# A change to a kernel

A Trainium2 kernel in raw Bass. Each change is traced through the code before it is run; then its result is given, and at the end why.

## The inputs

From the reference program:

~~~python
kernel_name = 'mk_flamingo_gated_d4_seqx_r8_8ba167'
~~~

The reference program's inputs, by name, type and shape:

~~~text
x: float32 [8, 100, 128]
ctx_1024: float32 [8, 1444, 128]
mask_1x1xSxS2_ik0: int32 [1, 1, 100, 1444]
mask_BxS2_bf1: bool [8, 1444]
g_xattn: float32 [4]
g_ffn: float32 [4]
L0_xattn_Wq: float32 [128, 128]
L0_xattn_bq: float32 [128]
L0_xattn_Wk: float32 [128, 128]
L0_xattn_bk: float32 [128]
L0_xattn_Wv: float32 [128, 128]
L0_xattn_bv: float32 [128]
L0_xattn_Wo: float32 [128, 128]
L0_xattn_bo: float32 [128]
L0_ffn_w_router: float32 [128]
L0_ffn_W1: float32 [128, 512]
L0_ffn_b1: float32 [512]
L0_ffn_W2: float32 [512, 128]
L0_ffn_b2: float32 [128]
L1_xattn_Wqkv: float32 [128, 384]
L1_xattn_bqkv: float32 [384]
L1_xattn_Wqkv_aux: float32 [128, 384]
L1_xattn_bqkv_aux: float32 [384]
L1_xattn_Wo: float32 [128, 128]
L1_xattn_bo: float32 [128]
L1_xattn_g: float32 [16]
L1_ffn_slot_init: float32 [64, 128]
L1_ffn_slot_scale: float32 [64, 1]
L1_ffn_w1: float32 [64, 256]
L1_ffn_b1: float32 [64]
L1_ffn_w2: float32 [64, 64]
L1_ffn_b2: float32 [64]
L1_ffn_gru_wih: float32 [384, 128]
L1_ffn_gru_whh: float32 [384, 128]
L1_ffn_gru_bih: float32 [384]
L1_ffn_gru_bhh: float32 [384]
L1_ffn_wv: float32 [128, 128]
L1_ffn_bv: float32 [128]
L1_ffn_wo: float32 [128, 128]
L1_ffn_bo: float32 [128]
L1_ffn_tau: float32 [1]
L2_xattn_ln_x_g: float32 [128]
L2_xattn_ln_x_b: float32 [128]
L2_xattn_ln_l_g: float32 [128]
L2_xattn_ln_l_b: float32 [128]
L2_xattn_qn_g: float32 [64]
L2_xattn_kn_g: float32 [64]
L2_xattn_Wq: float32 [128, 1024]
L2_xattn_Wkv: float32 [128, 2048]
L2_xattn_Wout: float32 [1024, 128]
L2_xattn_bout: float32 [128]
L2_ffn_W_fc: float32 [512, 128]
L2_ffn_ln_w: float32 [512]
L2_ffn_ln_b: float32 [512]
L2_ffn_W_proj: float32 [128, 512]
L3_xattn_Wq: float32 [128, 128]
L3_xattn_bq: float32 [128]
L3_xattn_Wk: float32 [128, 128]
L3_xattn_bk: float32 [128]
L3_xattn_Wv: float32 [128, 128]
L3_xattn_bv: float32 [128]
L3_ffn_uzman_embeddings: float32 [8, 128]
L3_ffn_W1: float32 [8, 128, 512]
L3_ffn_b1: float32 [8, 512]
L3_ffn_W2: float32 [8, 512, 128]
L3_ffn_b2: float32 [8, 128]
L3_ffn_onbellek_durumu: float32 [8]
~~~

## The kernel

This version passes the check below. Parts that the changes do not touch are left out, as marked.

~~~python
from contextlib import ExitStack
import numpy as np
import concourse.bass as bass
from concourse import mybir
F32 = mybir.dt.float32
BF16 = mybir.dt.bfloat16
I32 = mybir.dt.int32
U8 = mybir.dt.uint8
ALU = mybir.AluOpType
ACT = mybir.ActivationFunctionType
AX = mybir.AxisListType
B, T, D = 8, 100, 128
H = 16
S2 = 1444
NCH = 12
CK = 121
LAST = S2 - (NCH - 1) * CK
KQ = S2 // 4
# ... lines 19 to 23 left out
BT = B * T
BD = B * D
HALF = BT // 2
BANK = 512
LN_EPS = 1e-5
OFF = -1e30
# ... lines 30 to 36 stand in the diff
    with ctx:
        def sb(name, shape, dt=F32):
            return ctx.enter_context(nc.sbuf_tensor(name, shape, dt))
        sems = {}
        def sem(name):
            if name not in sems:
                sems[name] = ctx.enter_context(nc.semaphore(name))
            return sems[name]
        x = sb("x", [T, B, D])
        xn = sb("xn", [T, B, D])
        xnT = sb("xnT", [D, BT])
        wideA = sb("wideA", [T, B, D])
        wideB = sb("wideB", [T, B + 1, D])
        small = sb("small", [128, 64])
        stat = sb("stat", [128, 8, 32])
        gates = sb("gates", [128, 8])
        ident = sb("ident", [128, 128])
        identb = sb("identb", [128, 128], BF16)
        low_rows = sb("low_rows", [32, 1])
        before = sb("before", [T, T])
        ones = sb("ones", [128, 128])
        W = {}
        late = sb("late", [128, 6144])
# ... lines 60 to 71 left out
        head_gates = sb("head_gates", [128, 2, H])
        ctxT = sb("ctxT", [D, (NCH + 1) * D])
        ctxk = sb("ctxk", [128, NCH + 1, D])
# ... lines 75 to 87 left out
        kst_w, o = carve(0, [128, 8 * S2 // 2])
        own_kst_w, o = carve(o, [128, 8 * T // 2])
        kparts_w, o = carve(o, [128, 3 * S2 // 2])
        own_kparts_w, o = carve(o, [128, 3 * BT // 2])
        Vo_w, o = carve(o, [128, 2 * NCH * H * 9])
        own_Vo_w, o = carve(o, [128, H * 9])
# ... lines 94 to 117 left out
        qparts = qparts_w.bitcast(BF16).rearrange("p (a k) -> p a k", a=3)
# ... lines 119 to 121 left out
        maskb = maskw.bitcast(BF16).rearrange("p (c q) -> p c q", c=NCH)
# ... lines 123 to 125 left out
        mB = sb("mB", [128, 4 * GROUP])
        queries = [w.bitcast(BF16).rearrange("p (h q) -> p h q", h=8)
                   for w in (M[:, 0:8 * T], M[:, 8 * T:16 * T], mB[:, 0:8 * T])]
        xkT = sb("xkT", [D, S2 + T])
        qeff = sb("qeff", [D, H, T])
# ... lines 131 to 140 stand in the diff
        big3, o = carve(o, [128, 1024])
        g0, o = carve(o, [128, 512])
        g1, o = carve(o, [128, 512])
# ... lines 144 to 175 left out
        kmask = sb("kmask", [128, B, NCH], U8)
        block = ctx.enter_context(nc.Block())
        def bank(i, parts, cols):
            return psum[0:parts, i, 0:cols]
        def slot(s, parts, cols):
            return psum[0:parts, 2 * s:2 * s + 2, 0:cols]
# ... lines 182 to 234 left out
        def layer2_uses():
            order = [("norm", 0, "act")]
# ... lines 237 to 249 left out
        def attention_order(layer):
            order, unweighed = [], []
            def weigh():
                order.append(("own_" * unweighed[0][0].startswith("own") + "weigh",) + unweighed.pop(0)[1:] + (None,))
            def exp(kind, j, u):
                order.append((kind, j, u, "act"))
                unweighed.append((kind, j, u))
                if len(unweighed) > LAG:
# ... lines 258 to 267 stand in the diff
                    order += [("keys", 1, 0, "act"), ("keys", 1, 1, "act"), ("parts", 1, 0, None)]
            use("row", 0, 0, "dve")
            placed, taken = 0, layer + 1
            for j in range(B):
                for u in range(2 * NCH):
# ... lines 273 to 281 left out
                    if layer == 1 and u in (11, 12):
# ... lines 283 to 293 stand in the diff
                    if j > 0 and u == LAG:
# ... lines 295 to 302 left out
            for k in range(taken + 2):
                use("turned", B - 1, k, None)
                use("taken", B - 1, k, None)
# ... lines 306 to 341 stand in the diff
                             ).then_inc(sem("ctx_keys_loaded"), 16)
                sp.dma_start(ctxk[0:LAST, NCH - 1, :], A["ctx"][b, (NCH - 1) * CK:S2, :]
                             ).then_inc(sem("ctx_keys_loaded"), 16)
            def stack_keys(layer, b, half):
                k0, k1 = (0, 6 * CK) if half == 0 else (6 * CK, S2)
                for r, part in enumerate(KEY_PART):
# ... lines 348 to 358 stand in the diff
                                 ).then_inc(sem("a1_own_keys_stacked"), 16)
            def place_shift(layer, g, b):
                sp.wait_ge(sem(f"a{layer}_shift_ready_{g}"), b + 1)
                for par in range(2):
# ... lines 363 to 370 stand in the diff
                def filled(*use):
                    sp.wait_ge(ring.full, ring.full_count(*use))
# ... lines 373 to 389 stand in the diff
                place_shift(layer, 0, 0)
                for b in range(B):
# ... lines 392 to 396 left out
                    if b + 2 < B:
# ... lines 398 to 410 stand in the diff
            load_keys(0, stage)
            for name in LATE_WEIGHTS:
                load_weight(name, "late_loaded")
# ... lines 414 to 420 left out
            sp.dma_start(ctxT[:, 0:S2], A["ctxT"][0]).then_inc(sem("ctxT_loaded"), 16)
            sp.wait_ge(sem("stages_by_dve"), STEP["arena_free_for_experts"])
            sp.dma_start(w3a, A["e_W1"]).then_inc(sem("experts_loaded"), 16)
            sp.dma_start(w3b, A["e_W2"]).then_inc(sem("experts_loaded"), 16)
            with sp.Fori(1, B) as b:
                sp.wait_ge(sem("a3_scores"), b)
                sp.dma_start(ctxT[:, 0:S2], A["ctxT"][b]).then_inc(sem("ctxT_loaded"), 16)
# ... lines 428 to 430 left out
            sp.dma_start(ctxT[:, 0:S2], A["ctxT"][0]).then_inc(sem("ctxT_loaded"), 16)
# ... lines 432 to 439 stand in the diff
        def _(pe):
            def mm(o, l, r, start=True, stop=True, **k):
                return pe.matmul(o, l, r, start=start, stop=stop, skip_group_check=True, **k)
# ... lines 443 to 451 stand in the diff
            def project(first, w, ws, signal):
                for half in range(2):
                    m = mm(bank(first + half, ws, HALF), w, xnT[:, half * HALF:(half + 1) * HALF])
                m.then_inc(sem(signal), 1)
            def attention(layer):
# ... lines 457 to 471 left out
                def weigh(exp, at, b, u, start, stop):
# ... lines 473 to 476 left out
                    for par in range(2):
                        for t in range(4):
# ... lines 479 to 481 left out
                            m = mm(psum[32 * t:32 * t + 9, at, col:col + T],
                                   Vo[0:r, b % 2, c, h, :] if exp == "exp" else own_Vo[0:r, h, :],
                                   P3[0:r, d % PROBS, k:k + T], start=start and par == 0, stop=stop)
                    m.then_inc(sem(p + "probs_used"), 1)
                for kind, b, u, who in ORDER[layer]:
# ... lines 487 to 499 stand in the diff
                            m = mm(bank(2 * s + i, D, KQ), wk[:, :], ctxT[:, c0:c0 + KQ])
                        m.then_inc(ring.full, 1)
                    elif kind == "values":
                        for k, c in enumerate(range(8) if u == 0 else range(8, NCH)):
                            m = mm(bank(2 * s + k // 4, ROWS[c], BANK)[:, (k % 4) * D:(k % 4 + 1) * D],
                                   ctxT[:, c * CK:c * CK + ROWS[c]], wv[:, :])
# ... lines 506 to 512 stand in the diff
                        for i in range(2):
                            k0 = (2 * (u // H) + i) * KQ
                            m = mm(bank(2 * s + i, T, KQ), queries[b % 3][0:SHIFT, pair, par * T:(par + 1) * T],
                                   stacks[b % 2][0:SHIFT, pair, k0:k0 + KQ])
                        m.then_inc(ring.full, 1)
                    elif kind == "own_max":
                        if u == 0:
                            pe.wait_ge(sem(p + "own_keys_stacked"), 16 * 6 * (b + 1))
                        for k in range(8):
                            pair, par = 4 * u + k // 2, k % 2
# ... lines 523 to 525 left out
                    elif kind in ("row", "own_row"):
                        g = int(kind == "own_row")
                        pe.wait_ge(sem(p + f"max_ready_{g}"), b + 1)
# ... lines 529 to 534 stand in the diff
                        if u == 0:
                            pe.wait_ge(sem(p + "shift_placed_1"), 32 * (b + 1))
                        scores(s, T, own_keys_st, 0, (queries[b % 3], 4 * u), SHIFT + 8, None)
                    elif kind == "weigh":
                        if u == 0:
                            pe.wait_ge(ring.emptied["act"], ring.emptied_count("values", b, 1))
# ... lines 541 to 550 left out
                    elif kind == "turned":
                        at = 6 + b % 2
# ... lines 553 to 560 left out
                        elif u == G:
                            m = pe.transpose(bank(at, D, T), heads[:, :], ident[0:T, 0:T])
                        else:
# ... lines 564 to 573 stand in the diff
            project(2, wr_bc[:, :], T, "router_scores")
            for k in range(8):
# ... lines 576 to 578 left out
                mm(bank(4 + k % 4, 128, HALF), W["f0W1"][:, f * 128:(f + 1) * 128],
                   xnT[:, half * HALF:(half + 1) * HALF]).then_inc(sem("ffn0_hidden_psum"), 1)
# ... lines 581 to 586 left out
            m.then_inc(sem("ffn0_out"), 1)
# ... lines 588 to 594 left out
            pe.wait_ge(sem("stages_by_dve"), STEP["layer1_setup"])
# ... lines 596 to 599 left out
            pe.transpose(bank(3, D, NSLOT), g0[0:NSLOT, 0:D], ident[0:NSLOT, 0:NSLOT]).then_inc(sem("slots_by_pe"), 1)
            pe.wait_ge(sem("slots_by_dve"), STEP["slot_mean"])
            mm(bank(2, NSLOT, 1), W["f1w1b"][:, :], small[:, 8:9]).then_inc(sem("slots_by_pe"), 1)
# ... lines 603 to 649 left out
            def filled(m):
                m.then_inc(ring.full, 1)
# ... lines 652 to 665 left out
            def carry_queries(b):
# ... lines 667 to 672 left out
                pe.wait_ge(ring.emptied["act"], ring.emptied_count(b, "turned", 0))
# ... lines 674 to 701 left out
            pe.wait_ge(sem("stages_by_dve"), STEP["latents_ready"])
# ... lines 703 to 707 left out
            with pe.Fori(0, B) as b:
# ... lines 709 to 749 left out
                for c in range(13):
# ... lines 751 to 759 left out
                    for h in range(H):
                        at = 32 * (h % 4)
# ... lines 762 to 778 left out
            pe.wait_ge(sem("stages_by_dve"), STEP["ternary_sums"])
            mm(bank(2, 128, 2), ones[:, :], small[:, 16:18]).then_inc(sem("ternary_scale"), 1)
            turn_xn(5)
            pe.wait_ge(sem("stages_by_dve"), STEP["ternary_ready"])
# ... lines 783 to 809 left out
            pe.wait_ge(sem("stages_by_act"), STEP["q3T_ready"])
# ... lines 811 to 813 left out
            pe.wait_ge(sem("stages_by_dve"), STEP["layer3_setup"])
            def scores3(b):
                pe.wait_ge(sem("ctxT_loaded"), 32 * CTX_LOADS + 16 * b + 16)
# ... lines 817 to 839 left out
            pe.transpose(bank(2, D, E3), g0[0:E3, 0:D], ident[0:E3, 0:E3]).then_inc(sem("experts_by_pe"), 1)
# ... lines 841 to 844 left out
            def expert_hidden(e):
                for k in range(8):
# ... lines 847 to 850 left out
                    mm(bank(4 + q % 4, 128, HALF), w3a[:, e, f * 128:(f + 1) * 128],
                       xnT[:, half * HALF:(half + 1) * HALF]).then_inc(sem("f3_hidden_psum"), 1)
# ... lines 853 to 878 left out
        def _(act):
            own = [0]
            def link(i):
                own[0] += 1
                i.then_inc(sem("act_step"), 1)
                act.wait_ge(sem("act_step"), own[0])
# ... lines 885 to 890 left out
                take_roots(stat[0:T, 4, 0:8], stat[0:T, 3, 0:8])
# ... lines 892 to 918 stand in the diff
                        else:
                            act.copy(mask_rows[:, 8 * CK:S2], bank(2 * s, T, S2 - 8 * CK)).then_inc(ring.emptied["act"], 1)
                    elif kind == "keys":
# ... lines 922 to 925 left out
                        k0, k1 = u * 2 * KQ, (u + 1) * 2 * KQ
                        act.activation(kf[:, k0:k1].rearrange("p (a k) -> p a k", a=2), slot(s, D, KQ), ACT.Identity,
                                       bias=bk[:, 0:1])
                        act.activation(kparts[:, 0, k0:k1].rearrange("p (a k) -> p a k", a=2), slot(s, D, KQ),
                                       ACT.Identity, bias=bk[:, 0:1]).then_inc(ring.emptied["act"], 1)
# ... lines 931 to 936 stand in the diff
                                act.wait_ge(sem(p + "probs_used"), ring.probs("exp", b - 2, 2 * NCH - 1) + 1)
                            act.copy(Vo[0:CK, b % 2, 0:8, :, 0:8],
                                     slot(s, CK, BANK).rearrange("p a (c h d) -> p (a c) h d", h=H, d=HD)
                                     ).then_inc(ring.emptied["act"], 1)
                        else:
                            act.copy(Vo[0:CK, b % 2, 8:11, :, 0:8],
                                     bank(2 * s, CK, 3 * D).rearrange("p (c h d) -> p c h d", h=H, d=HD))
# ... lines 944 to 949 stand in the diff
                        if d >= PROBS:
# ... lines 951 to 957 stand in the diff
            act.activation(small[0:T, 0:8], stat[0:T, 0, 0:8], ACT.Exp, scale=-1.0).then_inc(sem("stages_by_act"), 1)
# ... lines 959 to 965 left out
            act.wait_ge(sem("stages_by_dve"), STEP["q1_split"])
            act.activation(qf.rearrange("p (a k) -> p a k", a=2), slot(2, D, HALF), ACT.Identity,
                           bias=W["bk1"][:, 0:1]).then_inc(sem("stages_by_act"), 1)
# ... lines 969 to 978 left out
            for half in range(2):
                act.activation(hid[0:NSLOT, 0, half * HALF:(half + 1) * HALF], bank(4 + half, NSLOT, HALF),
                               ACT.Gelu, bias=small[0:NSLOT, 10:11]).then_inc(sem("f1_hidden"), 1)
            act.wait_ge(sem("slots_by_dve"), STEP["logits_shifted"])
            act.activation(big2[0:T, 0:512], big2[0:T, 0:512], ACT.Exp).then_inc(sem("slots_by_act"), 1)
# ... lines 984 to 989 left out
            act.activation(g0[:, :], g0[:, :], ACT.Exp, scale=-1.0).then_inc(sem("slots_by_act"), 1)
            act.wait_ge(sem("slots_by_dve"), STEP["gate_z_sum"])
            act.activation(big3[:, 0:512], big3[:, 0:512], ACT.Exp, scale=-1.0).then_inc(sem("slots_by_act"), 1)
            act.wait_ge(sem("slots_by_dve"), STEP["gate_n_sum"])
            act.activation(g3[:, :], g3[:, :], ACT.Tanh).then_inc(sem("slots_by_act"), 1)
# ... lines 995 to 1003 left out
            act.wait_ge(sem("stages_by_dve"), STEP["latents_ready"])
# ... lines 1005 to 1009 left out
            def take_norms(b, r, c, at):
                act.wait_ge(sem("a2_squares_summed"), event(b, c))
                act.activation(n2[0:r, at, :], n2[0:r, at, :], ACT.Sqrt).then_inc(sem("a2_norms"), 1)
            def copy_context(b):
# ... lines 1014 to 1019 left out
                act.copy(xkT[:, 8 * CK:S2], bank(2 * s, D, S2 - 8 * CK)).then_inc(ring.emptied["act"], 1)
# ... lines 1021 to 1024 left out
            def carry(b):
                take_norms(b, T, 13, 0)
                act.wait_ge(ring.full, ring.full_count(b, "turned", 0))
                act.activation(xnT[:, :].rearrange(pair, a=2), slot(ring.slot_of("turned", 0), D, HALF), ACT.Copy,
                               scale=small[:, 30:31]).then_inc(ring.emptied["act"], 1)
# ... lines 1030 to 1034 left out
            def place_context():
                act.copy(ctxk[:, :, :], stage).then_inc(sem("a2_stage_copied"), 1)
            def copy_values(b):
                act.wait_ge(sem("a2_heads_by_pe"), 3 * b + 2)
                act.copy(xnT[:, :].rearrange(pair, a=2), slot(3, D, HALF)).then_inc(sem("a2_heads_by_act"), 1)
# ... lines 1040 to 1043 left out
            with act.Fori(0, B) as b:
# ... lines 1045 to 1070 left out
                for half in range(2):
                    act.wait_ge(ring.full, ring.full_count(b, "shift", half))
                    act.copy(mB[:, 2 * half * GROUP:(2 * half + 2) * GROUP].rearrange(pair, a=2),
                             slot(ring.slot_of("shift", half), 128, GROUP)).then_inc(ring.emptied["act"], 1)
# ... lines 1075 to 1112 left out
            act.activation(q3T[:, :].rearrange("p (a k) -> p a k", a=2), slot(1, D, HALF), ACT.Identity,
                           bias=W["bq3"][:, 0:1]).then_inc(sem("stages_by_act"), 1)
            act.wait_ge(sem("qe3_psum"), 1)
            act.copy(qe3[:, 0:BT].rearrange("p (a k) -> p a k", a=2), slot(0, D, HALF)).then_inc(sem("stages_by_act"), 1)
            with act.Fori(0, B) as b:
# ... lines 1118 to 1125 left out
                act.copy(AT3[:, :], bank(7, D, T)).then_inc(sem("a3_context_copied"), 1)
# ... lines 1127 to 1129 left out
            act.activation(small[0:E3, 40:41], small[0:E3, 40:41], ACT.Sqrt).then_inc(sem("norms_ready"), 1)
# ... lines 1131 to 1141 left out
            act.activation(g3[0:T, 0:64], g3[0:T, 0:64], ACT.Exp).then_inc(sem("experts_by_act"), 1)
# ... lines 1143 to 1148 left out
        def _(pool):
            def split_keys(layer, copied, count):
                p = f"a{layer}_"
                pool.wait_ge(*copied)
                pool.tensor_tensor(kr, kf, kparts[:, 0, :], ALU.subtract).then_inc(sem(p + "keys_rest"), 1)
# ... lines 1154 to 1161 stand in the diff
                    if kind == "own_row":
                        if b > 0:
                            pool.wait_ge(sem("a1_probs_used"), ring.probs("own_exp", b - 1, 1) + 1)
# ... lines 1165 to 1176 left out
        def _(dve):
            own = [0]
            def link(i):
                own[0] += 1
                i.then_inc(sem("dve_step"), 1)
                dve.wait_ge(sem("dve_step"), own[0])
# ... lines 1183 to 1202 left out
            def add_residual(psum_pair, gate):
                link(dve.scalar_tensor_tensor(
                    out=x[:, :, :].rearrange("p (a b) d -> p a (b d)", a=2), in0=psum_pair,
                    scalar=gates[0:T, gate:gate + 1],
# ... lines 1207 to 1227 stand in the diff
                link(dve.tensor_copy(parts[:, 1, :], rest))
                link(dve.tensor_tensor(parts[:, 2, :], rest, parts[:, 1, :], ALU.subtract))
            def prepare_later_layers():
                dve.wait_ge(sem("later_loaded"), LATER_LOADS)
                link(dve.tensor_copy(wr_bc[:, :], W["f0wr"][:, 0:1].broadcast_to([D, T])))
                dve.wait_ge(sem("stages_by_act"), STEP["head_gate_exp"])
                link(dve.tensor_scalar(head_gates[:, 0, :], head_gates[:, 0, :], 1.0, None, ALU.add))
                link(dve.reciprocal(head_gates[:, 0, :], head_gates[:, 0, :]))
                link(dve.tensor_scalar(head_gates[:, 1, :], head_gates[:, 0, :], -1.0, 1.0, ALU.mult, ALU.add))
                link(dve.tensor_scalar(small[:, 25:26], small[:, 24:25], 1.0, None, ALU.add))
                link(dve.reciprocal(small[:, 26:27], small[:, 25:26]))
                link(dve.tensor_tensor(small[:, 27:28], W["bva1"][:, :], W["bv1"][:, :], ALU.subtract))
                link(dve.scalar_tensor_tensor(out=bv1[:, :], in0=small[:, 27:28], scalar=small[:, 26:27],
                                              in1=W["bv1"][:, :], op0=ALU.mult, op1=ALU.add))
                link(dve.tensor_scalar(small[:, 30:31], W["gq2"][:, 0:1], W["gk2"][:, 0:1], DH ** -0.5, ALU.mult, ALU.mult))
                link(dve.tensor_scalar(kbias[:, :, :], kmask[:, :, :], 0, OFF, ALU.is_equal, ALU.mult))
            def attention(layer):
                ring = rings[layer]
                p = f"a{layer}_"
                G = layer + 1
# ... lines 1248 to 1256 stand in the diff
                    link(dve.tensor_copy(places[:, :, 1, :], places[:, :, 0, :]))
                    if layer == 0:
# ... lines 1259 to 1262 left out
                for kind, b, u, who in ORDER[layer]:
# ... lines 1264 to 1266 left out
                    if kind == "max":
                        n = maxes.index((kind, b, u))
                        top = tops[:, b % 2, u % H, u // H:u // H + 1]
                        if layer == 0:
                            if n == 0:
                                dve.wait_ge(ring.emptied["act"], ring.emptied_count("mask", 0, 1))
                            if n >= 2:
                                dve.wait_ge(ring.emptied["dve"], ring.emptied_count(*maxes[n - 2]))
                            k0 = u // H * 2 * KQ
# ... lines 1276 to 1292 left out
                    elif kind in ("row", "own_row"):
                        g = int(kind == "own_row")
                        link(dve.tensor_copy(high[:, :], bank(2 * s, 32, T)))
                        link(dve.scalar_tensor_tensor(out=hl[:, g, :], in0=high[:, :], scalar=low_rows[:, 0:1],
# ... lines 1297 to 1302 stand in the diff
                    elif kind == "own_sums":
                        dve.wait_ge(sem(p + "probs_used"), ring.probs("own_exp", b, 1) + 1)
                        dve.tensor_copy(own_summed[:, :], bank(6 + (b + 1) % 2, 128, GROUP)
                                        ).then_inc(sem(p + "own_sums_copied"), 1)
                    elif kind == "taken":
                        at = 6 + b % 2
                        dve.wait_ge(sem(p + "heads_by_pe"), b * nf + u + 1)
                        if u < G:
                            turned = bank(at, T, BANK).rearrange("p (h d) -> p h d", h=H)
# ... lines 1312 to 1326 left out
                link(dve.scalar_tensor_tensor(out=x[:, :, :], in0=attended[:, 0:BD].rearrange("p (b d) -> p b d", b=B),
                                              scalar=gates[0:T, layer:layer + 1], in1=x[:, :, :],
# ... lines 1329 to 1341 stand in the diff
            flat = wideA[:, :, :].rearrange("p b d -> p (b d)")
            sr = flat[:, 0:BT].rearrange("p (b t) -> p b t", b=B)
# ... lines 1344 to 1357 left out
            dve.wait_ge(sem("stages_by_act"), STEP["router_exp"])
# ... lines 1359 to 1363 left out
            dve.wait_ge(sem("ffn0_out"), 1)
            link(dve.tensor_tensor(wideA[:, :, :].rearrange("p (a b) d -> p a b d", a=2),
                                   slot(0, T, BANK).rearrange("p a (b d) -> p a b d", b=4),
                                   stat[0:T, 7, 0:8].rearrange("p (a b) -> p a b", a=2).unsqueeze(3)
# ... lines 1368 to 1375 stand in the diff
            split(qparts, qf, qr)
            dve.sem_inc(sem("stages_by_dve"), 1)
            dve.wait_ge(sem("stages_by_act"), STEP["k1_ready"])
# ... lines 1379 to 1381 left out
            dve.sem_inc(sem("stages_by_dve"), 1)
# ... lines 1383 to 1400 left out
            def scale(b, step):
# ... lines 1402 to 1421 left out
            dve.sem_inc(sem("stages_by_dve"), 1)
# ... lines 1423 to 1500 left out
            dve.sem_inc(sem("stages_by_dve"), 1)
# ... lines 1502 to 1631 left out
            dve.sem_inc(sem("stages_by_dve"), 1)
# ... lines 1633 to 1640 left out
            dve.sem_inc(sem("stages_by_dve"), 1)
# ... lines 1642 to 1663 left out
            dve.sem_inc(sem("stages_by_dve"), 1)
# ... lines 1665 to 1674 left out
            dve.wait_ge(sem("stages_by_act"), STEP["qe3_ready"])
            dve.sem_inc(sem("stages_by_dve"), 1)
# ... lines 1677 to 1690 left out
            dve.wait_ge(sem("stages_by_act"), STEP["qe3_ready"])
# ... lines 1692 to 1798 left out
            dve.sem_inc(sem("stages_by_dve"), 1)
def milestones(*names):
    return {name: i + 1 for i, name in enumerate(names)}
STEP = {}
# ... lines 1803 to 1816 left out
SHIFT = 16 * 6
# ... lines 1818 to 1820 left out
QUERY_PART = (0, 1, 2, 0, 1, 0)
# ... lines 1822 to 1824 left out
def kernel(**inputs):
# ... lines 1826 to 1925 left out
    arrays, A = {}, {}
    for name, a in p.items():
        a = np.ascontiguousarray(a)
        arrays["in_" + name] = a
        A[name] = nc.dram_tensor("in_" + name, a.shape, mybir.dt.from_np(a.dtype), kind="ExternalInput").ap()
# ... lines 1931 to 1934 left out
~~~

## The check

Each version is built for the chip and then run in the instruction-level simulator with its race detector on. The run must end, and the outputs must be finite and agree with the reference within bounds. A version can fail by a data race, a semaphore race, a deadlock, NaN or inf, wrong values, a read of memory that it has not written, or a refusal by the build. The simulator fills memory that was never written with NaN and refuses most reads of bytes that still belong to an earlier tile.

## Change 1, to the kernel above

~~~diff
--- before.py
+++ after.py
@@ -30,7 +30,8 @@
 GROUP = 4 * T
 ROWS = [CK] * (NCH - 1) + [LAST]
 LATE_WEIGHTS = ("q2", "kv2", "k2T", "out2", "f2fc", "f2proj")
-FIRST_WEIGHTS = ("q0", "k0", "v0", "o0", "bq0", "bk0", "bv0", "bo0")
+FIRST_KEYS, FIRST_QUERIES = ("k0", "bk0"), ("q0", "bq0")
+FIRST_WEIGHTS = ("v0", "o0", "bv0", "bo0")
 PAIR_OF_ONES = 1.0 + 0x3F80 / 2 ** 23
 def flamingo(nc, A, out):
     ctx = ExitStack()
@@ -131,10 +132,10 @@
         Psum = sb("Psum", [128, 4 * GROUP])
         kf = Psum[:, 0:S2]
         kr = qeff[:, :, :].rearrange("p h q -> p (h q)")[:, 0:S2]
-        qf = Psum[:, 0:BT]
-        qr = qeff[:, :, :].rearrange("p h q -> p (h q)")[:, 0:BT]
+        qf = xkT[:, 0:BT]
+        qr = mB[:, 8 * T:8 * T + BT]
         vs = lat[:, 0:B, :]
-        maski = Psum[:, 0:NCH * T]
+        maski = ctxk[:, :, :].rearrange("p c d -> p (c d)")[:, 0:NCH * T]
         hid, o = carve(0, [128, 4, BT])
         big1, o = carve(o, [128, 1024])
         big2, o = carve(o, [128, 1024])
@@ -258,10 +259,12 @@
                     weigh()
             def use(kind, j, u, who):
                 order.append((kind, j, u, who))
+            order += [("keys", 0, 0, "act"), ("keys", 0, 1, "act")]
+            if layer == 0:
+                order += [("queries", 0, 0, None)]
+            order += [("parts", 0, 0, None), ("values", 0, 0, "act"), ("values", 0, 1, "act")]
             if layer == 0:
                 order += [("mask", 0, 0, "act"), ("mask", 0, 1, "act")]
-            order += [("keys", 0, 0, "act"), ("keys", 0, 1, "act"), ("parts", 0, 0, None),
-                      ("values", 0, 0, "act"), ("values", 0, 1, "act")]
             for m in range(MAXES):
                 use("max", 0, m, "dve")
                 if m == 12:
@@ -283,11 +286,11 @@
                         exp("own_exp", j, u - 11)
                     if layer == 1 and u == 16:
                         use("own_sums", j, 0, None)
-                    if j + 1 < B and u in (3, 4):
-                        use("values", j + 1, u - 3, "act")
-                    if j + 2 < B and u in (7, 8):
-                        use("keys", j + 2, u - 7, "act")
-                    if j + 2 < B and u == 11:
+                    if j + 1 < B and u in (1, 2):
+                        use("values", j + 1, u - 1, "act")
+                    if j + 2 < B and u in (6, 7):
+                        use("keys", j + 2, u - 6, "act")
+                    if j + 2 < B and u == 10:
                         use("parts", j + 2, 0, None)
                     if j + 1 < B and u == 20:
                         use("row", j + 1, 0, "dve")
@@ -306,36 +309,50 @@
             return order
         ORDER = [attention_order(0), attention_order(1)]
         rings = [Ring("a0", 3, ORDER[0]), Ring("a1", 3, ORDER[1]), Uses("a2", *layer2_uses())]
+        def queue_queries(engine, layer, b):
+            for par in range(2):
+                for r, part in enumerate(QUERY_PART):
+                    engine.dma_start(queries[b % 3][16 * r + 8 * par:16 * r + 8 * par + 8, :, par * T:(par + 1) * T],
+                                     qparts[64 * par:64 * par + 64, part, b * T:(b + 1) * T]
+                                     ).then_inc(sem(f"a{layer}_queries_stacked_{b % 2}"), 16)
         @block.sync
         def _(sp):
-            sp.dma_start(x[:, :, :], A["x"].rearrange("b t d -> t b d")).then_inc(sem("first_loaded"), 16)
-            for tile, name in ((ident, "c_ident"), (identb, "c_identb"), (low_rows, "c_low_rows"),
-                               (before, "c_before"), (gates, "gates")):
-                sp.dma_start(tile[:, :], A[name]).then_inc(sem("first_loaded"), 16)
             def load_weight(name, signal):
                 t = W[name]
                 sl = tuple(slice(None) for _ in t.shape)
                 sp.dma_start(t[sl], A["w_" + name]).then_inc(sem(signal), 16)
-            for name in FIRST_WEIGHTS:
-                load_weight(name, "first_loaded")
+            def load_context(b):
+                sp.dma_start(ctxT[:, 0:S2], A["ctxT"][b]).then_inc(sem("ctxT_loaded"), 16)
+            sp.dma_start(x[:, :, :], A["x"].rearrange("b t d -> t b d")).then_inc(sem("x_loaded"), 16)
+            load_context(0)
+            for name in FIRST_KEYS:
+                load_weight(name, "key_weights_loaded")
+            sp.dma_start(ident[:, :], A["c_ident"]).then_inc(sem("query_weights_loaded"), 16)
+            for name in FIRST_QUERIES:
+                load_weight(name, "query_weights_loaded")
             sp.dma_start(maski.bitcast(I32).rearrange("p (c q) -> p c q", c=NCH)[0:CK, 0:NCH - 1, :],
                          A["mask0"][0:(NCH - 1) * CK, :].rearrange("(c p) q -> p c q", p=CK)
                          ).then_inc(sem("first_loaded"), 16)
             sp.dma_start(maski.bitcast(I32).rearrange("p (c q) -> p c q", c=NCH)[0:LAST, NCH - 1, :],
                          A["mask0"][(NCH - 1) * CK:S2, :]).then_inc(sem("first_loaded"), 16)
-            sp.dma_start(ctxT[:, 0:S2], A["ctxT"][0]).then_inc(sem("ctxT_loaded"), 16)
-            for name in W:
-                if name not in FIRST_WEIGHTS and name not in LATE_WEIGHTS:
+            for tile, name in ((identb, "c_identb"), (low_rows, "c_low_rows"), (before, "c_before"), (gates, "gates")):
+                sp.dma_start(tile[:, :], A[name]).then_inc(sem("first_loaded"), 16)
+            for name in FIRST_WEIGHTS:
+                load_weight(name, "first_loaded")
+            def load_later(part):
+                names = [name for name in W
+                         if name not in FIRST_KEYS + FIRST_QUERIES + FIRST_WEIGHTS + LATE_WEIGHTS]
+                for name in names[part::3]:
                     load_weight(name, "later_loaded")
-            sp.wait_ge(sem("stages_by_dve"), STEP["key_mask_cleared"])
-            with nc.allow_non_contiguous_dma(reason="a small mask, keys onto partitions"):
-                for bb in range(B):
-                    sp.dma_start(kmask[0:CK, bb, 0:NCH - 1],
-                                 A["mask2"][bb, 0:(NCH - 1) * CK].rearrange("(c p) -> p c", p=CK)
-                                 ).then_inc(sem("later_loaded"), 16)
-                    sp.dma_start(kmask[0:LAST, bb, NCH - 1:NCH],
-                                 A["mask2"][bb, (NCH - 1) * CK:S2].rearrange("(c p) -> p c", c=1)
-                                 ).then_inc(sem("later_loaded"), 16)
+            def load_key_masks(which):
+                with nc.allow_non_contiguous_dma(reason="a small mask, keys onto partitions"):
+                    for bb in which:
+                        sp.dma_start(kmask[0:CK, bb, 0:NCH - 1],
+                                     A["mask2"][bb, 0:(NCH - 1) * CK].rearrange("(c p) -> p c", p=CK)
+                                     ).then_inc(sem("later_loaded"), 16)
+                        sp.dma_start(kmask[0:LAST, bb, NCH - 1:NCH],
+                                     A["mask2"][bb, (NCH - 1) * CK:S2].rearrange("(c p) -> p c", c=1)
+                                     ).then_inc(sem("later_loaded"), 16)
             def load_keys(b, ctxk=ctxk):
                 sp.dma_start(ctxk[0:CK, 0:NCH - 1, :],
                              A["ctx"][b, 0:(NCH - 1) * CK, :].rearrange("(c p) d -> p c d", p=CK)
@@ -348,11 +365,7 @@
                     sp.dma_start(stacks[b % 2][16 * r:16 * r + 16, :, k0:k1], kparts[:, part, k0:k1]
                                  ).then_inc(sem(f"a{layer}_keys_stacked_{half}"), 16)
             def stack_queries(layer, b):
-                for par in range(2):
-                    for r, part in enumerate(QUERY_PART):
-                        sp.dma_start(queries[b % 3][16 * r + 8 * par:16 * r + 8 * par + 8, :, par * T:(par + 1) * T],
-                                     qparts[64 * par:64 * par + 64, part, b * T:(b + 1) * T]
-                                     ).then_inc(sem(f"a{layer}_queries_stacked"), 16)
+                queue_queries(sp, layer, b)
             def stack_own_keys(b):
                 for r, part in enumerate(KEY_PART):
                     sp.dma_start(own_keys_st[16 * r:16 * r + 16, :, :], own_kparts[:, part, b * T:(b + 1) * T]
@@ -363,8 +376,6 @@
                     row = SHIFT + 4 * g + 2 * par
                     sp.dma_start(queries[b % 3][row:row + 2, :, par * T:(par + 1) * T], hl[16 * par:16 * par + 16, g, :]
                                  ).then_inc(sem(f"a{layer}_shift_placed_{g}"), 16)
-            def load_context(b):
-                sp.dma_start(ctxT[:, 0:S2], A["ctxT"][b]).then_inc(sem("ctxT_loaded"), 16)
             for layer in (0, 1):
                 ring = rings[layer]
                 p = f"a{layer}_"
@@ -373,17 +384,16 @@
                 if layer == 1:
                     sp.wait_ge(rings[0].full, rings[0].full_count("values", B - 1, 1))
                     load_context(0)
-                sp.wait_ge(sem(p + "query_parts_ready"), 1)
-                stack_queries(layer, 0)
-                stack_queries(layer, 1)
-                if layer == 1:
+                    sp.wait_ge(sem(p + "query_parts_ready"), 1)
+                    stack_queries(layer, 0)
                     stack_own_keys(0)
-                sp.wait_ge(sem(p + "ones_set"), 1)
                 sp.wait_ge(sem(p + "keys_split"), 1)
                 for half in range(2):
                     stack_keys(layer, 0, half)
                 filled("values", 0, 1)
                 load_context(1)
+                sp.wait_ge(sem(p + "query_parts_ready"), 1)
+                stack_queries(layer, 1)
                 sp.wait_ge(sem(p + "keys_split"), 2)
                 stack_keys(layer, 1, 0)
                 stack_keys(layer, 1, 1)
@@ -398,13 +408,18 @@
                         filled("values", b + 1, 1)
                         load_context(b + 2)
                         stack_queries(layer, b + 2)
-                    if layer == 1 and b + 1 < B:
-                        filled("own_exp", b, 1)
-                        stack_own_keys(b + 1)
+                    if layer == 0 and b < 3:
+                        load_later(b)
+                    if layer == 0 and 3 <= b < 5:
+                        sp.wait_ge(sem("stages_by_dve"), STEP["key_mask_cleared"])
+                        load_key_masks(range(4 * b - 12, 4 * b - 8))
                     if b + 2 < B:
                         sp.wait_ge(sem(p + "keys_split"), b + 3)
                         filled("exp", b, NCH - 1)
                         stack_keys(layer, b + 2, 0)
+                    if layer == 1 and b + 1 < B:
+                        filled("own_exp", b, 1)
+                        stack_own_keys(b + 1)
                     if b + 1 < B:
                         place_shift(layer, 0, b + 1)
             sp.wait_ge(sem("stages_by_dve"), STEP["stage_cleared"])
@@ -432,8 +447,8 @@
             sp.wait_ge(sem("stages_by_dve"), STEP["y_ready"])
             sp.dma_start(out.rearrange("b t d -> t b d"), x[:, :, :]).then_inc(sem("y_stored"), 16)
             sp.wait_ge(sem("y_stored"), 16)
-        FIRST_LOADS = 16 * (1 + 5 + len(FIRST_WEIGHTS) + 2)
-        LATER_LOADS = 16 * (len(W) - len(FIRST_WEIGHTS) - len(LATE_WEIGHTS) + 2 * B)
+        FIRST_LOADS = 16 * (2 + 4 + len(FIRST_WEIGHTS))
+        LATER_LOADS = 16 * (len(W) - len(FIRST_KEYS + FIRST_QUERIES + FIRST_WEIGHTS) - len(LATE_WEIGHTS) + 2 * B)
         LATE_LOADS = 16 * len(LATE_WEIGHTS)
         CTX_LOADS = B
         @block.tensor
@@ -443,9 +458,10 @@
             def turn_xn(n):
                 pe.wait_ge(sem("xn_ready"), n + 1)
                 n = n if n < 4 else n - 1
+                at = 6 if n == 0 else 0
                 for half in range(2):
                     for i in range(4):
-                        m = pe.transpose(bank(half, D, BANK)[:, i * T:(i + 1) * T], xn[:, 4 * half + i, :],
+                        m = pe.transpose(bank(at + half, D, BANK)[:, i * T:(i + 1) * T], xn[:, 4 * half + i, :],
                                          ident[0:T, 0:T])
                     m.then_inc(sem("xnT_in_psum"), 1)
                 pe.wait_ge(sem("xnT_ready"), 2 * n + 2)
@@ -487,13 +503,23 @@
                     if who:
                         ring.before_fill(pe, kind, b, u)
                         s = ring.slot_of(kind, b, u)
-                    if kind == "mask":
+                    if kind == "queries":
+                        pe.wait_ge(sem("query_weights_loaded"), 16 * 3)
+                        turn_xn(0)
+                        project(4, W["q0"][:, :], D, "q0_projected")
+                        pe.wait_ge(sem("a0_query_parts_ready"), 1)
+                        pe.wait_ge(sem("first_loaded"), FIRST_LOADS)
+                    elif kind == "mask":
+                        if u == 0:
+                            pe.wait_ge(sem("stages_by_dve"), STEP["layer0_setup"])
                         for k, c in enumerate(range(8) if u == 0 else range(8, NCH)):
                             m = mm(bank(2 * s + k // 4, T, BANK)[:, (k % 4) * CK:(k % 4) * CK + ROWS[c]],
                                    maskb[0:ROWS[c], c, :], identb[0:ROWS[c], 0:ROWS[c]])
                         m.then_inc(ring.full, 1)
                     elif kind == "keys":
                         if u == 0:
+                            if layer == 0 and b == 0:
+                                pe.wait_ge(sem("key_weights_loaded"), 16 * 2)
                             pe.wait_ge(sem("ctxT_loaded"), 16 * CTX_LOADS * layer + 16 * b + 16)
                         for i in range(2):
                             c0 = (2 * u + i) * KQ
@@ -506,7 +532,7 @@
                         m.then_inc(ring.full, 1)
                     elif kind == "max":
                         if u == 0:
-                            pe.wait_ge(sem(p + "queries_stacked"), 16 * 12 * max(b + 1, 2))
+                            pe.wait_ge(sem(p + f"queries_stacked_{b % 2}"), 16 * 12 * (b // 2 + 1))
                         if u % H == 0:
                             pe.wait_ge(sem(p + f"keys_stacked_{u // H}"), 16 * 6 * (b + 1))
                         pair, par = u % H // 2, u % 2
@@ -529,6 +555,8 @@
                         pe.transpose(bank(2 * s, 32, T), mx[:, g, :], ident[0:T, 0:T]).then_inc(ring.full, 1)
                     elif kind == "exp":
                         if u == 0:
+                            if layer == 1 and b == 0:
+                                pe.wait_ge(sem("a1_ones_set"), 1)
                             pe.wait_ge(sem(p + "shift_placed_0"), 32 * (b + 1))
                         scores(s, ROWS[u // 2], stacks[b % 2], u // 2 * CK, (queries[b % 3], 4 * (u % 2)), SHIFT + 4, u // 2)
                     elif kind == "own_exp":
@@ -564,10 +592,6 @@
                             mm(bank(at, T, D), headsT[:, :], wo[:, :], stop=False)
                             m = mm(bank(at, T, D), ones[0:1, 0:T], bo[0:1, :], start=False)
                         m.then_inc(sem(p + "heads_by_pe"), 1)
-            pe.wait_ge(sem("first_loaded"), FIRST_LOADS)
-            turn_xn(0)
-            project(2, W["q0"][:, :], D, "q0_projected")
-            pe.wait_ge(sem("stages_by_dve"), STEP["layer0_setup"])
             attention(0)
             pe.wait_ge(sem("later_loaded"), LATER_LOADS)
             turn_xn(1)
@@ -892,27 +916,24 @@
             def turned(n):
                 root_of_rows()
                 n = n if n < 4 else n - 1
+                at = 6 if n == 0 else 0
                 for half in range(2):
                     act.wait_ge(sem("xnT_in_psum"), 2 * n + half + 1)
-                    act.copy(xnT[:, half * HALF:(half + 1) * HALF], bank(half, D, HALF)
+                    act.copy(xnT[:, half * HALF:(half + 1) * HALF], bank(at + half, D, HALF)
                              ).then_inc(sem("xnT_ready"), 1)
-            act.wait_ge(sem("first_loaded"), FIRST_LOADS)
-            act.activation(gates[:, :], gates[:, :], ACT.Tanh).then_inc(sem("stages_by_act"), 1)
             def attention(layer):
                 ring = rings[layer]
                 p = f"a{layer}_"
                 bk = W["bk0"] if layer == 0 else W["bka1"]
                 if layer == 0:
-                    act.wait_ge(sem("later_loaded"), LATER_LOADS)
-                    act.activation(small[:, 24:25], W["g1"][:, :], ACT.Exp, scale=-1.0)
-                    act.activation(head_gates[:, 0, :], W["g1heads"][:, :], ACT.Exp, scale=-1.0
-                                   ).then_inc(sem("stages_by_act"), 1)
-                act.wait_ge(sem(p + "query_parts_ready"), 1)
+                    act.wait_ge(sem("key_weights_loaded"), 16 * 2)
                 for kind, b, u, who in ORDER[layer]:
                     if who == "act":
                         s = ring.slot_of(kind, b, u)
                         act.wait_ge(ring.full, ring.full_count(kind, b, u))
-                    if kind == "mask":
+                    if kind == "queries":
+                        turned(0)
+                    elif kind == "mask":
                         if u == 0:
                             act.copy(mask_rows[:, 0:8 * CK].rearrange("p (a k) -> p a k", a=2), slot(s, T, 4 * CK)
                                      ).then_inc(ring.emptied["act"], 1)
@@ -931,6 +952,12 @@
                     elif kind == "parts":
                         act.wait_ge(sem(p + "keys_rest"), b + 1)
                         act.copy(kparts[:, 1, :], kr).then_inc(sem(p + "key_parts_2"), 1)
+                        if layer == 0 and b == 0:
+                            act.wait_ge(sem("a0_query_parts_ready"), 1)
+                            queue_queries(act, 0, 0)
+                            act.wait_ge(sem("first_loaded"), FIRST_LOADS)
+                            act.activation(gates[:, :], gates[:, :], ACT.Tanh).then_inc(sem("stages_by_act"), 1)
+                            act.wait_ge(sem("ones_placed"), 1)
                     elif kind == "values":
                         if u == 0:
                             if b >= 2:
@@ -944,6 +971,11 @@
                             act.copy(Vo[0:LAST, b % 2, 11, :, 0:8],
                                      bank(2 * s, LAST, BANK)[:, 3 * D:4 * D].rearrange("p (h d) -> p h d", h=H)
                                      ).then_inc(ring.emptied["act"], 1)
+                            if layer == 0 and b == B - 2:
+                                act.wait_ge(sem("later_loaded"), LATER_LOADS)
+                                act.activation(small[:, 24:25], W["g1"][:, :], ACT.Exp, scale=-1.0)
+                                act.activation(head_gates[:, 0, :], W["g1heads"][:, :], ACT.Exp, scale=-1.0
+                                               ).then_inc(sem("stages_by_act"), 1)
                     elif kind in ("exp", "own_exp"):
                         r = ROWS[u // 2] if kind == "exp" else T
                         d = ring.probs(kind, b, u)
@@ -951,7 +983,6 @@
                             act.wait_ge(sem(p + "probs_used"), d - PROBS + 1)
                         act.activation(P3[0:r, d % PROBS, :].rearrange("p (a k) -> p a k", a=2), slot(s, r, GROUP), ACT.Exp
                                        ).then_inc(ring.emptied["act"], 1)
-            turned(0)
             attention(0)
             turned(1)
             act.wait_ge(sem("router_columns"), 1)
@@ -1154,8 +1185,18 @@
                 pool.wait_ge(sem(p + "key_parts_2"), count)
                 pool.tensor_tensor(kparts[:, 2, :], kr, kparts[:, 1, :], ALU.subtract
                                    ).then_inc(sem(p + "keys_split"), 1)
+            pool.memset(Vo_w, 1.0).then_inc(sem("pool_set"), 1)
+            pool.memset(own_Vo_w, 1.0).then_inc(sem("pool_set"), 1)
+            pool.memset(own_kst_w, PAIR_OF_ONES).then_inc(sem("pool_set"), 1)
+            pool.wait_ge(sem("pool_set"), 3)
+            pool.memset(own_kst_w[SHIFT:SHIFT + 4, :], 0.0).then_inc(sem("ones_placed"), 1)
+            pool.wait_ge(sem("ones_placed"), 1)
             for layer in (0, 1):
                 ring = rings[layer]
+                if layer == 1:
+                    pool.wait_ge(sem("ffn0_out"), 1)
+                    pool.memset(kst_w[SHIFT:SHIFT + 4, 0:4 * BT], PAIR_OF_ONES).then_inc(sem("a1_ones_set"), 1)
+                    pool.wait_ge(sem("a1_ones_set"), 1)
                 for kind, b, u, who in ORDER[layer]:
                     if kind == "keys" and u == 1:
                         split_keys(layer, (ring.emptied["act"], ring.emptied_count("keys", b, 1)), b + 1)
@@ -1207,21 +1248,16 @@
                     in1=x[:, :, :].rearrange("p (a b) d -> p a (b d)", a=2), op0=ALU.mult, op1=ALU.add))
             dve.memset(kmask[:, :, :].rearrange("p a b -> p (a b)"), 0).then_inc(sem("stages_by_dve"), 1)
             link(dve.memset(ones[:, :], 1.0))
-            link(dve.memset(Vo_w, 1.0))
-            link(dve.memset(own_Vo_w, 1.0))
             for tile in (M, mB):
-                link(dve.memset(tile[:, :], 0.0))
-            link(dve.memset(kst_w, PAIR_OF_ONES))
-            link(dve.memset(late[:, 0:8 * S2 // 2], PAIR_OF_ONES))
-            link(dve.memset(own_kst_w, PAIR_OF_ONES))
-            link(dve.memset(own_kst_w[SHIFT:SHIFT + 4, :], 0.0))
-            dve.sem_inc(sem("a0_ones_set"), 1)
-            dve.wait_ge(sem("first_loaded"), FIRST_LOADS)
+                link(dve.memset(tile[:, 0:8 * T] if tile is mB else tile[:, :], 0.0))
+            dve.wait_ge(sem("x_loaded"), 16)
             norm_x()
-            link(dve.memset(maskb, 0.0))
             mi = maski.bitcast(I32).rearrange("p (c q) -> p c q", c=NCH)
-            link(dve.tensor_scalar(maskb[0:CK, 0:NCH - 1, :], mi[0:CK, 0:NCH - 1, :], 0, OFF, ALU.is_equal, ALU.mult))
-            link(dve.tensor_scalar(maskb[0:LAST, NCH - 1, :], mi[0:LAST, NCH - 1, :], 0, OFF, ALU.is_equal, ALU.mult))
+            def place_mask():
+              dve.wait_ge(sem("first_loaded"), FIRST_LOADS)
+              link(dve.memset(maskb, 0.0))
+              link(dve.tensor_scalar(maskb[0:CK, 0:NCH - 1, :], mi[0:CK, 0:NCH - 1, :], 0, OFF, ALU.is_equal, ALU.mult))
+              link(dve.tensor_scalar(maskb[0:LAST, NCH - 1, :], mi[0:LAST, NCH - 1, :], 0, OFF, ALU.is_equal, ALU.mult))
             def split(parts, src, rest):
                 link(dve.tensor_copy(parts[:, 0, :], src))
                 link(dve.tensor_tensor(rest, src, parts[:, 0, :], ALU.subtract))
@@ -1248,9 +1284,9 @@
                 bv = W["bv0"] if layer == 0 else bv1
                 nf = G + 2
                 link(dve.memset(psum[:, 6:8, :], 1.0))
-                dve.sem_inc(sem(p + "sums_cleared"), 1)
                 if layer == 0:
-                    prepare_later_layers()
+                    for w in (kst_w, late[:, 0:8 * S2 // 2]):
+                        link(dve.memset(w[SHIFT:SHIFT + 4, :], PAIR_OF_ONES))
                 def place_max(g, src):
                     places = mx[:, g, :].rearrange("p (a r h) -> p a r h", a=2, r=2)
                     link(dve.tensor_reduce(places[:, :, 0, :], src, AX.X, ALU.max, negate=True))
@@ -1297,6 +1333,8 @@
                                                       in1=bank(2 * s, 32, T), op0=ALU.mult, op1=ALU.add))
                         dve.sem_inc(ring.emptied["dve"], 1)
                         dve.sem_inc(sem(p + f"shift_ready_{g}"), 1)
+                        if layer == 0 and b == B - 1:
+                            prepare_later_layers()
                     elif kind == "sums":
                         dve.wait_ge(sem(p + "probs_used"), ring.probs("exp", b, 2 * NCH - 1) + 1)
                         dve.tensor_copy(summed[:, :], bank(6 + b % 2, 128, GROUP)).then_inc(sem(p + "sums_copied"), 1)
@@ -1329,13 +1367,15 @@
                                               op0=ALU.mult, op1=ALU.add))
                 dve.wait_ge(ring.emptied["dve"], sum(u[3] == "dve" for u in ring.uses))
                 dve.wait_ge(sem(p + "keys_split"), B)
-            dve.wait_ge(sem("stages_by_act"), STEP["gates_ready"])
+            dve.wait_ge(sem("query_weights_loaded"), 16 * 3)
             dve.wait_ge(sem("q0_projected"), 1)
-            link(dve.tensor_scalar(qf.rearrange("p (a k) -> p a k", a=2), slot(1, D, HALF), W["bq0"][:, 0:1],
+            link(dve.tensor_scalar(qf.rearrange("p (a k) -> p a k", a=2), slot(2, D, HALF), W["bq0"][:, 0:1],
                                    HD ** -0.5, ALU.add, ALU.mult))
             split(qparts, qf, qr)
+            dve.sem_inc(sem("a0_query_parts_ready"), 1)
+            place_mask()
             dve.sem_inc(sem("stages_by_dve"), 1)
-            dve.sem_inc(sem("a0_query_parts_ready"), 1)
+            dve.wait_ge(sem("stages_by_act"), STEP["gates_ready"])
             attention(0)
             norm_x()
             dve.wait_ge(sem("router_scores"), 1)
@@ -1368,8 +1408,6 @@
                                    .broadcast_to([T, 2, 4, D]), ALU.mult))
             link(dve.tensor_tensor(x[:, :, :], x[:, :, :], wideA[:, :, :], ALU.add))
             norm_x()
-            link(dve.memset(kst_w[:, 0:4 * BT], PAIR_OF_ONES))
-            dve.sem_inc(sem("a1_ones_set"), 1)
             dve.wait_ge(sem("q1_projected"), 1)
             link(dve.tensor_scalar(qf.rearrange("p (a k) -> p a k", a=2), slot(1, D, HALF), W["bq1"][:, 0:1],
                                    HD ** -0.5, ALU.add, ALU.mult))
~~~

### Trace

1. The hunks in order.
 - Constants: `FIRST_KEYS`, `FIRST_QUERIES` and a shorter `FIRST_WEIGHTS`.
 - Views: `qf` to `xkT`, `qr` to `mB[:, 8T:8T+BT]`, `maski` to `ctxk`.
 - Order: keys, then `queries`, parts, values, mask; values at u 1,2, keys at 6,7, parts at 10.
 - `queue_queries` uses `queries_stacked_{b % 2}`; loads are split over `x_loaded`, `key_weights_loaded`, `query_weights_loaded`, `first_loaded`, `later_loaded`.
 - sync: later weights and key masks go inside the layer 0 loop, and `stack_own_keys` moves down.
 - PE: `turn_xn(0)` uses banks 6,7; q0 goes to banks 4,5; new waits.
 - Act: roots and Tanh move into `attention`, and the gate Exp moves within it, to the values branch.
 - Pool: memsets of `Vo_w`, `own_Vo_w`, `own_kst_w`, and of `kst_w` rows 96-99 in layer 1.
 - DVE: memsets shrink, `place_mask` and `prepare_later_layers` move, `sums_cleared` and the `ones_set` increments go.

2. View bounds. `qf` takes 800 of xkT's 1544 columns. `qr` takes mB columns 800 to 1600 of 4*400 = 1600. `queries[2]` is mB 0:800, so the two are disjoint. `maski` takes 1200 of 13*128 = 1664. All fit, and no tile grows. mB's upper half is no longer zeroed, but its first reader, `split`, follows the write of `rest`; layer 2 copies over all 1600 columns.

3. Load counts. `first_loaded`: 2 masks + 4 tiles + 4 weights = 10, matching `16 * (2 + 4 + len(FIRST_WEIGHTS))`. Key weights are 2; query weights are ident, q0, bq0 = 3. Slices `names[part::3]` for b = 0, 1, 2 partition the later names; masks for b = 3, 4 are `range(0,4)` and `range(4,8)`, 16 DMAs = 2B. All waits ask for the full total, so no partial count is misused.

4. Does the start deadlock? PE does keys 0 and 1 into slots 0 and 1 after `key_weights_loaded` 32 and ctxT. Act copies both, then enters `turned(0)`. DVE norms x after `x_loaded`. PE transposes into banks 6,7, Act copies them, PE projects into banks 4,5. DVE waits `q0_projected`, reads `slot(2, ...)`, splits, and increments `a0_query_parts_ready`. PE waits on that before values 0 fills slot 2, so the bank reuse is ordered. Pool needs only Act's key copies, then Act's `key_parts_2`. Act then waits for query parts, `first_loaded` and `ones_placed`; none depends on a later Act instruction. DVE waits `gates_ready` after `place_mask`, and Act's Tanh needs only loads. No cycle here.

5. Banks 6,7: DVE memsets `psum[:, 6:8, :]` at the start of attention. Act's reads end before `xnT_ready` 2, which PE awaits before `q0_projected`, which DVE awaits. This is ordered. The transposes leave written-bits set, but weigh's `start=start and par == 0` covers each quadrant; the Trainium skill's PSUM page says such a matmul clears the bank's bits on its quadrants.

6. `sums_cleared` loses its increment. Does a wait remain? No printed line waits on it, and the diff removes none; lines 457-471 and 541-550 are left out. On the printed lines the order still exists: memset, then row on DVE, `shift_ready_0`, the placing DMA, `shift_placed_0`, exp, weigh.

7. Rows 96-99 of both stacks. DVE writes them before any row; exp waits `shift_placed_0`, which follows. DMAs fill only rows 0-95, which are disjoint, so dropping sp's `ones_set` wait is harmless. Max reads only `0:SHIFT`. Own scores read up to SHIFT+8 of `own_kst_w`, which Pool fills whole, then zeroes 96-99 after `pool_set` 3. Partition 96 starts a quadrant, and GpSimd memset of SBUF is legal.

8. Act writes `Vo` after Pool's ones: `act.wait_ge(sem("ones_placed"), 1)` precedes the first values copy, and Pool increments it after all three memsets. Closed.

9. Layer 1: `hid` takes 3200 columns of the arena, over `kst_w`. Pool waits `ffn0_out` 1, the last reader, and memsets rows 96-99 of columns 0:3200. PE's first exp waits `a1_ones_set`. Stack DMAs to rows 0-95 wait `a1_keys_split` 1, which Pool increments after the same wait. `stack_own_keys(0)` writes past column 5776, so outside hid.

10. Two query semaphores. Batch 0 brings 192 to `_0`; PE waits 192*(0//2+1) = 192. Can batch 2 add early? Its DMAs come after `place_shift(layer, 0, 0)`, which needs batch 0's row, after PE's wait. Batch 3 follows `filled("values", 2, 1)`, in j = 1, after batch 1's max. Last: b = 7 waits 768 on `_1` = four batches. No mixed counts.

11. Buffer reuse with values earlier. At b, `filled("values", b+1, 1)` now means j = b, u = 2. Queries of b-1 (same buffer modulo 3) were last read by PE in j = b-1; matmuls finish in program order by the TensorE page. ctxT's batch b+1 keys (j = b-1, u 6,7) and values are also done. Keys b+2 at u = 6 wait ctxT count 16*(b+2)+16 in layer 0, and 16 * CTX_LOADS more in layer 1. Closed.

12. Values at u = 1: Act waits for `probs_used` of exp (b-2, 23). In j, that weigh is emitted once LAG exps of j have entered. With LAG 2 it precedes values at u = 1. With LAG 3 PE needs only exp (j,2) more, which fits three slots if few fills lie between. A larger LAG could fill the ring behind the blocked values copy. LAG and lines 273-281 are left out, so a deadlock is not shown, but this is the tightest place.

13. Keys at u = 6 reuse `kparts`; the guards in 922-925 and the sp lines 392-396 are left out. The sp waits that are printed, `keys_split` b+3 (parts at u = 10) and exp (b, 11), lie before own_exp at u 11,12, so moving `stack_own_keys` after them builds no cycle.

14. Act in layer 1 no longer waits for query parts. That wait kept kf from qf and kr from qr; the views are now disjoint. PE's ring start is behind `layer1_setup` as far as the printed text shows.

15. `stages_by_act` order: Tanh, then the head gate Exp at values (6,1), then the later ones, as before. Values 6 falls in j = 5; sp has issued all later loads by b = 4, which awaits nothing later than j = 4 events. DVE needs `head_gate_exp` at row 7, in j = 6, u = 20. `stages_by_dve`: kmask memset, then layer0_setup after `place_mask`, unchanged in order. The mask's first DVE use waits `emptied_count("mask", 0, 1)`, and PE's mask waits layer0_setup.

16. Weighing: no fault is established on printed lines. Riskiest by effect is the new q0 use of banks 4,5, closed by `pe.wait_ge(sem("a0_query_parts_ready"), 1)`. Remaining doubt is deadlock, from LAG or an unseen wait on `sums_cleared`. The forecast is a pass.

Verdict before the run: it passes the check (chance of passing: 73 in 100).

### Result

The version passed the check. It also gave the right result on a Trainium2 chip.

## Why change 1 passed

A near version failed with a data race:

~~~text
RaceCondition: Serialization hazard (Pool instruction with Q7 core 0 writing SBUF partitions 96-111 then Pool instruction with Q7 core 6 writing SBUF partitions 96-111): the earlier instruction is Pool instruction #8 and engine Pool is only synchronized with Pool instructions through #7 when the current instruction issues; two Q7 cores both reading, or both writing, the same 16 SBUF partitions at the same time can corrupt data and hang the Pool engine (seen on trn2 hardware). Make the Pool engine wait for the earlier instruction's completion before it issues the current one.
Earlier instruction:
[cut]
~~~

From that version to this one:

~~~diff
--- before.py
+++ after.py
@@ -1191,4 +1191,5 @@
             pool.wait_ge(sem("pool_set"), 3)
             pool.memset(own_kst_w[SHIFT:SHIFT + 4, :], 0.0).then_inc(sem("ones_placed"), 1)
+            pool.wait_ge(sem("ones_placed"), 1)
             for layer in (0, 1):
                 ring = rings[layer]
@@ -1196,4 +1197,5 @@
                     pool.wait_ge(sem("ffn0_out"), 1)
                     pool.memset(kst_w[SHIFT:SHIFT + 4, 0:4 * BT], PAIR_OF_ONES).then_inc(sem("a1_ones_set"), 1)
+                    pool.wait_ge(sem("a1_ones_set"), 1)
                 for kind, b, u, who in ORDER[layer]:
                     if kind == "keys" and u == 1:
~~~

The easiest place to break is Pool's new run of memsets. `own_kst_w` is filled on all 128 partitions, then `pool.memset(own_kst_w[SHIFT:SHIFT + 4, :], 0.0)` starts at partition 96. Counted from the operand's start, Q7 core 0 serves 96-99 there, while in a 128-partition instruction core 6 serves 96-111. The same partitions therefore pass from one core to another between Pool instructions.

`pool.wait_ge(sem("pool_set"), 3)` covers the way in. The way out needs `pool.wait_ge(sem("ones_placed"), 1)`, before Pool's next full-width instruction, likely the `tensor_tensor` in `split_keys`. The near version lacked that wait and the one on `a1_ones_set` after the layer 1 memset. Its message names core 0 writing 96-111, then core 6 writing 96-111, with Pool synchronized only through #7 when #8 was the earlier instruction. The message does not print the second instruction; the likely pair is the zeroing of rows 96-99 and the first `split_keys` subtraction.

The Trainium skill's GPSIMD page supports it: consecutive Pool instructions are no barrier between cores. `split_keys` waits for Act's key copies, which do not depend on the memset, so nothing else orders them.

The trace in hindsight. The forecast was right. Steps 4, 10 and 11 close the main ordering risks, but step 7 passes over the deciding one: it cites `pool_set` 3 and the legality of a start at 96, and never asks what follows the zeroing on Pool. Step 9 likewise names `a1_ones_set` only as PE's wait. Step 16's riskiest access, banks 4,5, is ordered as said, but is not where the near version broke. Recounted, the bounds of step 2, the load counts of step 3 and the 192 and 768 of step 10 hold. One clause of step 4 is too narrow: Act's Tanh needs not only loads, since on Act it also stands behind the waits on `keys_rest` and `a0_query_parts_ready`; Pool and DVE raise these without needing the Tanh, so the step's finding of no cycle stands. Steps 6, 12, 13 and 14 rest partly on left-out lines; the pass settles the deadlock doubts over LAG and an unseen `sums_cleared` wait.

To carry over. When memsets move to Pool and one starts at a partition other than its neighbours' start, check that Pool waits for completion both before and after it, since the cores are counted from each operand's start.
